# A change to a kernel

A Trainium2 kernel in raw Bass. Each change is traced through the code before it is run; then its result is given, and at the end why.

## The inputs

From the reference program:

~~~python
kernel_name = 'mk_adaln_d2_jaxref_r8_752cd1'
~~~

The reference program's inputs, by name, type and shape:

~~~text
L0_attn_x: float32 [4, 256, 256]
L0_attn_Wq: float32 [256, 2048]
L0_attn_Wk: float32 [256, 2048]
L0_attn_Wv: float32 [256, 2048]
L0_attn_Wz: float32 [256, 2048]
L0_attn_Wa: float32 [256, 16]
L0_attn_Wb: float32 [256, 16]
L0_attn_conv_q_w: float32 [2048, 4]
L0_attn_conv_k_w: float32 [2048, 4]
L0_attn_conv_v_w: float32 [2048, 4]
L0_attn_norm_w: float32 [2048]
L0_attn_Wout: float32 [2048, 256]
L0_ffn_lut: float32 [16]
L0_ffn_gate_idx: int32 [688, 256]
L0_ffn_up_idx: int32 [688, 256]
L0_ffn_down_idx: int32 [256, 688]
L0_c: float32 [4, 256]
L0_wmod: float32 [256, 1536]
L1_attn_wq_codes: float32 [256, 2048]
L1_attn_wq_scales: float32 [8, 2048]
L1_attn_bq: float32 [2048]
L1_attn_wk_codes: float32 [256, 2048]
L1_attn_wk_scales: float32 [8, 2048]
L1_attn_bk: float32 [2048]
L1_attn_wv_codes: float32 [256, 2048]
L1_attn_wv_scales: float32 [8, 2048]
L1_attn_bv: float32 [2048]
L1_attn_wo_codes: float32 [2048, 256]
L1_attn_wo_scales: float32 [64, 256]
L1_attn_bo: float32 [256]
L1_ffn_norm_w: float32 [256]
L1_ffn_gate_w: float32 [32, 256]
L1_ffn_w13: float32 [32, 256, 256]
L1_ffn_w2: float32 [32, 128, 256]
L1_ffn_shared_gate_w: float32 [256, 128]
L1_ffn_shared_up_w: float32 [256, 128]
L1_ffn_shared_down_w: float32 [128, 256]
L1_c: float32 [4, 256]
L1_wmod: float32 [256, 1536]
~~~

## The kernel

This version passes the check below. Parts that the changes do not touch are left out, as marked.

~~~python
from contextlib import ExitStack
import concourse.bass as bass
from concourse import mybir
ALU = mybir.AluOpType
ACT = mybir.ActivationFunctionType
AX = mybir.AxisListType
F32 = mybir.dt.float32
F32R = mybir.dt.float32r
I32 = mybir.dt.int32
U32 = mybir.dt.uint32
P = 128
B, S, D = 4, 256, 256
T = B * S
KC = D // P
NT = T // P
HN = NT // 2
H, HD, TAPS = 16, 128, 4
# ... lines 18 to 20 left out
INTER, LUT = 688, 16
MT = -(-INTER // P)
UPC = KC * INTER
LUTC = 2 * UPC + MT * D
# ... lines 25 to 29 left out
E, TOPK, CAP = 32, 4, 256
NE = E + 1
ROW = D + E
SLOTS = E * CAP
NOWHERE = 1 << 20
RING, WRING = 6, 4
HALF = CAP // 2
# ... lines 37 to 41 left out
LATE_NTH = {e: n for n, e in enumerate(LATE.values())}
assert sorted(LATE_NTH) == list(range(WRING + AHEAD, E))
assert LW * H == LUTC and HD == P
# ... lines 45 to 48 left out
M_ALL = 324 + KC * E
REUSED = {"moe_T": "a0_q", "moe_x_hi": "a0_k", "moe_x_lo": "a0_v", "moe_ahead": "a0_w_hi", "moe_w_hi": "a0_ssq", "moe_w_lo": "a0_ssq_s", "moe_up_0": "a0_z", "moe_up_1": "a0_S", "moe_act": "a0_A",
          "moe_silu": "a0_o", "moe_eo_0": "a0_g", "moe_eo_1": "a0_gT", "moe_down": "a0_vT", "moe_xt": "a0_v_tok",
          "moe_sh_up": "a0_rc_k", "moe_mask": "a0_rc_q", "moe_count": "a0_rqk", "moe_sum": "a0_tap_k", "moe_xt_ps": "a0_gT_sb",
# ... lines 53 to 58 stand in the diff
    ctx = ExitStack()
    slot_rows = nc.dram_tensor("slot_rows", (SLOTS, ROW), F32, kind="Internal").ap()
    out_rows = nc.dram_tensor("out_rows", (T * TOPK, D), F32, kind="Internal").ap()
    sq_rows = nc.dram_tensor("sq_rows", (P, T), F32, kind="Internal").ap()
    bands = nc.dram_tensor("bands", (2, P, BAND), F32, kind="Internal").ap()
    named = {}
    def sg(name):
        name = REUSED.get(name, name)
        if name not in named:
            named[name] = ctx.enter_context(nc.semaphore(name))
        return named[name]
    def norm(tag, step, k=KC - 1):
        order = [t for t in ("n0a", "n0b", "r0", "n1a", "n1b", "n2a", "n2b", "n3a", "n4a", "n3b", "n4b")
                 if t not in {"mean": "r0 n4a n4b", "centred": "r0 n4a n4b", "scaled": "r0 n4a n4b", "out": "r0 n4a n4b", "sq": "r0",
                              "var": "r0", "std": "n0a n0b r0 n1a n1b n2a n2b"}.get(step, "").split()]
        if step in ("centred", "sq", "scaled", "out"):
            return sg("norm_" + step), order.index(tag) * KC + k + 1
# ... lines 76 to 81 stand in the diff
        r = int(name[-1])
        return sg(name), 16 * ((-(-(E - r) // RING) if "xb" in name else 1 + -(-(len(LATE) - r) // WRING)) + 1)
    def weights_in(e):
        if e < WRING:
# ... lines 86 to 88 left out
        return sg(f"moe_w{LATE_NTH[e] % WRING}"), 16 * (LATE_NTH[e] // WRING + 2)
    def rows_back(j, n):
        return loaded_last(f"moe_xb{2 * j + n}" if j < TOPK - 1 else f"moe_w{n}")
    def scattered(e):
# ... lines 93 to 102 stand in the diff
            return psum[:, i * 512:i * 512 + n]
        x_t, h_t = sb("x_t", KC * T), sb("h_t", KC * T)
        cst, par_in = sb("cst", C_ALL), sb("par_in", M_ALL)
        G, halves, lut_w_r = twice("G", H * T, H * T + LUTC)
        lut_w = G[:, H * T:H * T + LUTC]
        nowhere, nil = sb("nowhere", ROW), sb("nil", D)
# ... lines 109 to 114 left out
        small = sb("small", 680)
        used = [0]
        def few(n):
            v = small[:, used[0]:used[0] + n]
            used[0] += n
            assert used[0] <= 640
# ... lines 121 to 130 left out
        eps5, eps6 = few(1), few(1)
        nmax, rsum, rinv = few(8), few(8), few(8)
        lut, lut_step = few(LUT), few(PAIRS)
        tok4 = few(NT)
# ... lines 135 to 147 stand in the diff
            assert o <= ARENA, o
            return v
        UW = B * (S + PAD)
        (uq, uk, uv, cq, ck, cv0, cv1, qr, kr, sqq, sqk, ze, A,
         gm0, gm1, v_tok, zo, gates, swq, swk, wh0, wh1, wz) = carve(
# ... lines 153 to 160 left out
        wl0, wl1, wz_lo, w_hi0, w_hi1, wz_hi = carve(QKV, QKV, 2 * KC * P, QKV, QKV, 2 * KC * P, base=at_w, of=arena_r)
        w_lo, w_hi = [wl0, wl1], [w_hi0, w_hi1]
        wmod = [G[:, 0:KC * 6 * D], G[:, 4 * T:4 * T + KC * 6 * D]]
        ba_sb = G[0:2 * H, 6 * T:7 * T + PAD]
        n0_c, n0_sq, n0_d = [kr, sqk], [sqq, ze], [v_tok, A]
        ln_c, ln_sq, ln_b = carve(KC * T, KC * T, T)
        lv0, lv1, lb0, lb1 = carve((PAIRS - 1) * LC, (PAIRS - 1) * LC, LC, LC)
        lut_v, lut_b0 = [lv0, lv1], [lb0.bitcast(I32), lb1.bitcast(I32)]
        lut_bits = gm0[:, 0:3 * LC]
        (hsb,) = carve(MT * 512, base=3 * UW + 3 * T)
        v_last, sgb, fc, fsq, fb = sqq, [sqq[:, 0:512], sqq[:, 512:1024]], sqk, ze, A[:, 0:T]
        rb, sq_in = swq, swk
        (wg_h,) = carve(2 * UPC, base=UPPER, of=arena_r)
        wd_h, wd_l = halves[:, 10 * T + 512:12 * T], lut_w_r[:, 2 * UPC:LUTC]
        xf = [[halves[:, 0:T], halves[:, T:2 * T]], [halves[:, 2 * T:3 * T], halves[:, 3 * T:4 * T]]]
        hsb_h = carve(*[512] * MT, base=at_w, of=arena_r)
        (hsb_l,) = carve(MT * 512, base=3 * UW + 3 * T, of=arena_r)
        in_full = (0, 1)
        split_order = [m for m in range(MT) if m not in in_full] + list(in_full)
        (wout,) = carve(H * D, base=at_w)
        gc, gsq, gb = G[:, 8 * T:9 * T], G[:, 9 * T:10 * T], G[:, 10 * T:10 * T + 512]
        QK = 2 * KC * P
        (qh0, qh1, ql0, ql1, k_h, k_l, vh0, vh1, vl0, vl1) = carve(*[T] * 10, of=arena_r)
        p0, p1 = carve(512, 512, base=10 * T)
        pt_h, pt_l = carve(4 * 512, 4 * 512, base=11 * T, of=arena_r)
        code, scl, w10, w11 = carve(QKV, QKV, QKV, QKV, base=15 * T)
        wqh0, wqh1, wql0, wql1 = carve(QK, QK, QK, QK, base=15 * T + 4 * QKV, of=arena_r)
        (wo_c,) = carve(H * D, base=15 * T + 4 * QKV + 4 * QK)
        wo_s = G[:, 12 * T:12 * T + H * D]
# ... lines 190 to 195 stand in the diff
        we = [we0, we1, we2, we3]
        moe_tiles = carve(*[2 * ROW] * RING, *[CAP] * 4, *[2 * D] * RING, T, D, base=10 * T)
        xb, moe_tiles = moe_tiles[:RING], moe_tiles[RING:]
        sgl, aa, eo = moe_tiles[0:2], moe_tiles[2:4], moe_tiles[4:4 + RING]
# ... lines 200 to 206 stand in the diff
                       E, NT * ROW, EW, base=10 * T)
        *routes, caps, xt, wsh = routes
        route = [dict(zip(names, routes[0:len(names)])), dict(zip(names, routes[len(names):]))]
        def carve_g(o, *sizes):
            v = []
            for n in sizes:
                v.append(G[:, o:o + n])
                o += n
            assert o <= H * T
            return v
        sgs, aas, y0, _, o4 = carve_g(EW, T, T, KC * T, NT * ROW, NT * TOPK * D)
# ... lines 218 to 234 left out
        def down_part(t, j):
            return t[:, j * MT * P:(j + 1) * MT * P]
# ... lines 237 to 265 left out
        def part_var_pe(pe, tag, sq, at_bank=5):
            for t in range(HN):
                for k in range(KC):
                    pe.wait_ge(*norm(tag, "sq", k))
                    i = nc.tensor.matmul(bank(at_bank)[:, t:t + P], part(sq, k)[:, t * P:t * P + P], inv_d,
                                         start=(k == 0), stop=(k == KC - 1), skip_group_check=True)
# ... lines 272 to 279 left out
        def part_centre_dve(dve, tag, n, c, at_bank=4):
            dve.wait_ge(*norm(tag, "mean"))
            for k in range(KC):
                nc.vector.tensor_tensor(part(c, k), half(x_t, k, n), bank(at_bank), ALU.subtract).then_inc(norm(tag, "centred")[0], 1)
# ... lines 284 to 299 left out
        def part_shift_dve(dve, tag, n, l, c_, w_shift, w_scale):
            for k in range(KC):
                dve.wait_ge(*norm(tag, "scaled", k))
                for b in range(2 * n, 2 * n + 2):
                    c = slice(k * T + b * S, k * T + b * S + S)
# ... lines 305 to 313 left out
        def half_mean_pe(pe, tag, n, changed):
            for k in range(KC):
                pe.wait_ge(sg("x_new"), KC * changed + k + 1)
                i = nc.tensor.matmul(bank(4), inv_d, half(x_t, k, n), start=(k == 0), stop=(k == KC - 1))
            i.then_inc(norm(tag, "mean")[0], 1)
        def half_var_pe(pe, tag, n, at_bank):
            for t in range(HN):
                for k in range(KC):
                    pe.wait_ge(*norm(tag, "sq", k))
                    c = k * T + (n * HN + t) * P
                    i = nc.tensor.matmul(bank(at_bank)[:, t:t + P], ln_sq[:, c:c + P], inv_d,
                                         start=(k == 0), stop=(k == KC - 1), skip_group_check=True)
            i.then_inc(norm(tag, "var")[0], 1)
        def half_spread_pe(pe, tag, n):
            pe.wait_ge(*norm(tag, "diag"))
            nc.tensor.matmul(bank(4), ones, half(ln_b, 0, n), start=True, stop=True).then_inc(norm(tag, "spread")[0], 1)
# ... lines 330 to 407 left out
        def is_last(h, n=H):
            return isinstance(h, int) and h == n
# ... lines 410 to 412 left out
        def _(sp):
# ... lines 414 to 439 left out
            def turn(h, hh, par, ahead):
# ... lines 441 to 456 left out
                sp.dma_start(out_rows.rearrange("(h p r) c -> h p r c", h=H, p=P)[h],
                             nil.unsqueeze(1).broadcast_to([P, T * TOPK // (H * P), D])).then_inc(sg("moe_fill"), 16)
# ... lines 459 to 487 left out
            sp.wait_ge(sg("attn_out"), 2 * KC)
            sp.dma_start(wmod[1], a["wmod1"]).then_inc(again("in_wmod1")[0], 16)
            sp.wait_ge(sg("f_u"), 2 * MT)
# ... lines 491 to 494 left out
            sp.dma_start(wo_c, a["wo_codes"]).then_inc(sg("in_wo"), 16)
# ... lines 496 to 505 left out
            sp.wait_ge(sg("attn_out"), 4 * KC)
# ... lines 507 to 512 left out
            sp.wait_ge(*at("moe_in", 16 * NT * TOPK))
# ... lines 514 to 516 left out
            def load_choice(j, parts=2):
                for wait in scattered(E - TOPK + j):
                    sp.wait_ge(*wait)
                for n in range(parts):
                    c = slice(n * NT // parts, (n + 1) * NT // parts)
                    sp.dma_start(o4.rearrange("p (t j c) -> p t j c", t=NT, j=TOPK)[:, c, j],
                                 out_rows.rearrange("(t p j) c -> p t j c", t=NT, j=TOPK)[:, c, j]).then_inc(rows_back(j, n)[0], 16)
# ... lines 524 to 551 left out
        def _(pe):
# ... lines 553 to 573 left out
            def by_halves(dst, w_h, w_l, x_h, x_l, start, stop):
                nc.tensor.matmul(dst, w_l, x_h, start=start, stop=False, skip_group_check=True)
                nc.tensor.matmul(dst, w_h, x_l, start=False, stop=False, skip_group_check=True)
                return nc.tensor.matmul(dst, w_h, x_h, start=False, stop=stop, skip_group_check=True)
# ... lines 578 to 712 left out
            for m in range(KC):
                project_out(0, m, range(15, 16)).then_inc(sg("attn_out"), 1)
# ... lines 715 to 721 left out
            project_out(1, 0, range(13, 16)).then_inc(sg("attn_out"), 1)
            project_out(1, 1, range(0, 4))
            part_spread_pe(pe, "n1a", fb)
            project_out(1, 1, range(4, 16)).then_inc(sg("attn_out"), 1)
            def gate_up(n, m):
# ... lines 727 to 730 left out
                if not full:
                    pe.wait_ge(*at("f_x_lo", KC * (n + 1)))
                    pe.wait_ge(*at("f_w_lo", f_w_hi_at(m)))
# ... lines 734 to 745 left out
            def down(n):
                pe.wait_ge(*at("f_w_lo", MT - len(in_full) + 2))
                for m in range(MT):
                    r = min(P, INTER - m * P)
                    pe.wait_ge(*at("f_h_lo", n * MT + m + 1))
# ... lines 751 to 796 left out
            def turn1(h, hh, par, st):
                old = 1 - par
                def scores(b):
# ... lines 800 to 804 left out
                    for i in range(2):
                        c = slice(b * S + i * P, b * S + i * P + P)
                        m = by_halves(bank(4 + b % 2)[:, i * S:i * S + S], q_h[old][:, c], q_l[old][:, c],
                                      k_h[:, b * S:b * S + S], k_l[:, b * S:b * S + S], True, True)
                    m.then_inc(sg("a1_S"), 1)
# ... lines 810 to 832 left out
                if 1 in st:
                    if since(h, 2):
                        pe.wait_ge(sg("a1_o_sb"), h - 1)
# ... lines 836 to 844 left out
                if 1 in st:
                    v_tiles(slot(0), par, range(3, NT)).then_inc(sg("a1_v"), 1)
                if 2 in st:
                    pe.wait_ge(sg("a1_lo"), 3 * h + 2 if 1 in st else 3 * h)
                    pe.wait_ge(sg("a1_pt_lo"), 4 * h)
                    for b in range(B):
                        for j in range(2):
                            c, t = slice((2 * b + j) * P, (2 * b + j + 1) * P), slice(b * 512 + j * S, b * 512 + j * S + S)
                            m = by_halves(slot(1)[:, b * S:b * S + S], v_h[old][:, c], v_l[old][:, c], pt_h[:, t], pt_l[:, t],
# ... lines 854 to 858 left out
            half_mean_pe(pe, "n2b", 1, 3)
# ... lines 860 to 866 left out
            v_tiles(slot(3), 0, range(HN, NT)).then_inc(sg("a1_v"), 1)
            turns1(pe, turn1)
            pe.wait_ge(sg("a1_womul"), H // 2)
            pe.wait_ge(sg("a1_o_sb"), H)
            def logits(n):
                tag = ("n3a", "n3b")[n]
# ... lines 873 to 879 left out
            def turned_rows(n):
                pe.wait_ge(sg("xr"), KC * (n + 1))
                for t in range(HN):
                    for k in range(KC):
                        c = k * T + (n * HN + t) * P
                        i = nc.tensor.transpose(bank(n + 2 * (t // 2))[:, (t % 2) * D + k * P:(t % 2) * D + k * P + P],
                                                xr[:, c:c + P], ident)
                    if t % 2:
                        i.then_inc(sg("moe_xt_ps"), 1)
            def counts_before():
                pe.wait_ge(*at("moe_mask", 1))
                for t in range(HN):
                    nc.tensor.matmul(count_at(1).rearrange("p (t e) -> p t e", e=E), ones,
                                     over_tiles(route[0]["mk"][:, t * E:t * E + E], HN),
                                     start=(t == 0), stop=False, skip_group_check=True)
            def counts(n):
                pe.wait_ge(*at("moe_mask", n + 1))
                for s in range(HN):
                    i = nc.tensor.matmul(count_at(n)[:, s * E:HN * E], ones if s else strict, route[n]["mk"][:, 0:(HN - s) * E],
                                         start=(n == 0 and s == 0), stop=(s == HN - 1), skip_group_check=True)
                i.then_inc(sg("moe_count"), 1)
# ... lines 901 to 911 left out
                for m in range(KC):
                    i = nc.tensor.matmul(bank(2 * m + n), wsh[:, 2 * D + m * P:2 * D + m * P + P], aas[:, n * 512:n * 512 + 512],
                                         start=True, stop=True)
                    i.then_inc(sg("moe_sh_down"), 1)
# ... lines 916 to 934 stand in the diff
            half_spread_pe(pe, "n3b", 1)
            shared_up(0, (1,))
            routed_half(1)
            counts_before()
            counts(1)
            turned_rows(1)
            half_spread_pe(pe, "n4b", 1)
# ... lines 942 to 949 left out
            def turn_rows(e):
# ... lines 951 to 953 left out
                for k in range(KC):
                    for r in range(2):
                        i = nc.tensor.transpose(bank(e % 2)[:, k * CAP + r * P:k * CAP + r * P + P],
                                                xb[e % RING][:, r * ROW + k * P:r * ROW + k * P + P], ident)
                i.then_inc(sg("moe_T"), 1)
            def up_e(e):
# ... lines 960 to 963 left out
                for j in range(2):
                    for k in range(KC):
                        w, c = slice(k * D + j * P, k * D + j * P + P), slice(k * CAP, (k + 1) * CAP)
                        i = by_halves(bank(2 + 2 * (e % 2) + j)[:, 0:CAP], w_h[e % 2][:, w], w_l[e % 2][:, w],
# ... lines 968 to 991 left out
            for b in range(B):
                for m in range(KC):
                    nc.tensor.matmul(bank(KC * b + m, S), over[0:E, m * P:m * P + P], wov_t[0:E, b * S:b * S + S],
                                     start=True, stop=False, skip_group_check=True)
            def choice(t, j):
                for m in range(KC):
                    o = (t * TOPK + j) * D + m * P
                    i = nc.tensor.matmul(bank(KC * (t // 2) + m)[:, (t % 2) * P:(t % 2) * P + P], o4[:, o:o + P],
                                         diag3[:, t * P:t * P + P] if j else ident,
                                         start=False, stop=(j == 3), skip_group_check=True)
# ... lines 1002 to 1010 left out
        def _(act):
# ... lines 1012 to 1016 left out
            def copy_ba():
                act.wait_ge(sg("ba_ps"), 1)
                nc.scalar.activation(ba_sb[:, 0:T], psum[0:2 * H, 4 * 512:4 * 512 + T], ACT.Copy).then_inc(sg("ba_sb"), 1)
# ... lines 1020 to 1022 left out
            def upper0(h, hh, par):
# ... lines 1024 to 1026 left out
                nc.scalar.activation(w_hi[par], wh[par][:, 0:QKV], ACT.Copy).then_inc(sg("a0_w_hi"), 1)
            def silu_and_tap(h, w, s, dst):
# ... lines 1029 to 1041 left out
                nc.scalar.activation(by_batch(dst), by_batch(u[s])[:, :, 0:S], ACT.Copy,
# ... lines 1043 to 1055 left out
            def turn(h, hh, par, st, zq):
                if 3 in st:
# ... lines 1058 to 1068 left out
                    nc.scalar.activation(v_tok, G[:, bass.ds(h * T - KC * T, T)], ACT.Square).then_inc(sg("a0_sqo"), 1)
                if 4 in st:
                    upper0(h + 1, hh + par, 1 - par)
                if 1 in st:
                    if par == 0:
                        act.wait_ge(sg("a0_wz"), 32 * (hh + 1))
                        nc.scalar.activation(wz_hi, wz, ACT.Copy).then_inc(sg("a0_wz_hi"), 1)
# ... lines 1076 to 1122 left out
            for n in range(2):
                for k in range(KC):
                    act.wait_ge(*norm(("n0a", "n0b")[n], "out", k))
                    nc.scalar.activation(half(hh_h, k, n), half(h_t, k, n), ACT.Copy).then_inc(sg("in_hi"), 1)
# ... lines 1127 to 1133 left out
            nc.scalar.activation(rb, psum[:, 4 * 512:4 * 512 + T], ACT.Copy).then_inc(sg("rms_sb"), 1)
# ... lines 1135 to 1140 left out
            def upper_x(n):
                for k in range(KC):
                    act.wait_ge(*norm(("n1a", "n1b")[n], "out", k))
                    nc.scalar.activation(part(xf[n][0], k), half(h_t, k, n), ACT.Copy).then_inc(sg("f_x_hi"), 1)
            def upper_gate_up(m):
                act.wait_ge(sg("lut_done"), -(-2 * UPC // LC))
                act.wait_ge(sg("a0_sq_rows"), 16 * H)
                nc.scalar.activation(up_tile(wg_h, m), up_tile(lut_w, m), ACT.Copy).then_inc(sg("f_w_hi"), 1)
            def upper_down():
                act.wait_ge(sg("lut_done"), LCH)
                act.wait_ge(sg("attn_out"), 2 * KC)
                for j in range(2):
                    nc.scalar.activation(down_part(wd_h, j), down_part(lut_w[:, 2 * UPC:LUTC], j), ACT.Copy).then_inc(sg("f_w_hi"), 1)
            def upper_h(n, m):
                r = min(P, INTER - m * P)
                act.wait_ge(sg("f_h"), n * MT + m + 1)
                nc.scalar.activation(hsb_h[m][0:r, :], hsb[0:r, m * 512:m * 512 + 512], ACT.Copy).then_inc(sg("f_h_hi"), 1)
# ... lines 1158 to 1161 left out
            def silu_f(n, m):
                r, s = min(P, INTER - m * P), n * MT + m
# ... lines 1164 to 1167 left out
            def upper_in(n):
                for k in range(KC):
                    act.wait_ge(*norm(("n2a", "n2b")[n], "out", k))
                    nc.scalar.activation(half(g_h, k, n), half(h_t, k, n), ACT.Copy).then_inc(sg("in_hi"), 1)
            def upper_w1(h, par):
                act.wait_ge(sg("a1_wmul"), h + 1)
                nc.scalar.activation(w1_h[par], w1[par][:, 0:QK], ACT.Copy).then_inc(sg("a1_w_hi"), 1)
# ... lines 1175 to 1201 left out
            for m in range(3, MT):
                silu_f(1, m)
                upper_h(1, m - 1)
            upper_h(1, MT - 1)
# ... lines 1206 to 1209 left out
            def turn1(h, hh, par, st):
# ... lines 1211 to 1223 left out
                def pt_upper(b):
                    act.wait_ge(sg("a1_T"), 4 * (h - 1) + b + 1)
                    nc.scalar.activation(pt_h[:, b * 512:b * 512 + 512], bank(6 + b % 2), ACT.Copy).then_inc(sg("a1_pt_hi"), 1)
# ... lines 1227 to 1246 left out
                    pt_upper(3)
                if 1 in st:
                    act.wait_ge(sg("a1_v"), h + 1)
# ... lines 1250 to 1255 stand in the diff
                        .then_inc(sg("xr"), 1)
                half_std_act(act, ("n4a", "n4b")[n], n, 5, eps6)
                act.wait_ge(*at("moe_shifted", n + 1))
                nc.scalar.activation(route[n]["ex"], route[n]["lg"], ACT.Exp).then_inc(sg("moe_exp"), 1)
                for i in range(2):
                    act.wait_ge(*at("moe_xt_ps", 2 * n + i + 1))
                    for j in range(2):
                        t = n * HN + 2 * i + j
                        m = nc.scalar.activation(xt[:, t * ROW:t * ROW + D], bank(n + 2 * i)[:, j * D:j * D + D], ACT.Copy,
# ... lines 1265 to 1269 left out
            for n in range(2):
                half_square_act(act, ("n3a", "n3b")[n], ln_c, n, (("n3a", "n3b")[n], "centred"))
                half_std_act(act, ("n3a", "n3b")[n], n, 5, eps5)
                half_square_act(act, ("n4a", "n4b")[n], h_t, n, (("n3a", "n3b")[n], "out"))
# ... lines 1274 to 1277 left out
            nc.scalar.activation(wov_t[0:E, :], psum[0:E, 6 * 512:6 * 512 + T], ACT.Copy).then_inc(sg("moe_wov_sb"), 1)
            def rows_e(e):
# ... lines 1280 to 1282 left out
                nc.scalar.activation(x_h[e % 2], bank(e % 2), ACT.Copy).then_inc(sg("moe_x_hi"), 1)
            def weights_e(e):
# ... lines 1285 to 1287 left out
                nc.scalar.activation(w_h[e % 2], we_of(e)[:, 0:2 * D], ACT.Copy).then_inc(sg("moe_w_hi"), 1)
            def silu_e(e):
# ... lines 1290 to 1292 left out
                nc.scalar.activation(sgl[e % 2], bank(2 + 2 * (e % 2))[:, 0:CAP], ACT.Silu).then_inc(sg("moe_silu"), 1)
# ... lines 1294 to 1298 left out
            for e in range(E):
# ... lines 1300 to 1304 left out
                if e % 2:
# ... lines 1306 to 1309 left out
                    nc.scalar.activation(eo[e % RING], bank(7), ACT.Copy).then_inc(sg("moe_eo_1"), 1)
# ... lines 1311 to 1314 left out
            for t in range(NT):
                o = t * TOPK * D
                act.wait_ge(*rows_back(0, t // HN))
                nc.scalar.activation(o4[:, o:o + D], o4[:, o:o + D], ACT.Copy, scale=w4[:, t * TOPK:t * TOPK + 1])\
                    .then_inc(sg("moe_scaled"), 1)
        @block.vector
        def _(dve):
            def modulation(l, at_bank, ws, ps, base):
                n = KC * B
                done, c = sg("mod"), slice(ws[0] * n, (ws[-1] + 1) * n)
                dve.wait_ge(sg("mod_ps"), ps)
                nc.vector.tensor_copy(mod[l][:, c], bank(at_bank)[:, c]).then_inc(done, 1)
                dve.wait_ge(done, base + 1)
                for w in ws:
                    g = slice(w * n, w * n + n)
# ... lines 1330 to 1335 left out
                dve.wait_ge(done, base + 2)
                if GA in ws:
                    for w in (GA, GB):
                        g = slice(w * n, w * n + n)
                        i = nc.vector.tensor_tensor(mabs[:, g], mabs[:, g], mod[l][:, g], ALU.max)
                    i.then_inc(done, 1)
                    dve.wait_ge(done, base + 3)
                    for w in (GA, GB):
                        g = slice(w * n, w * n + n)
                        i = nc.vector.scalar_tensor_tensor(mod[l][:, g], msgn[:, g], -1.0, mabs[:, g], ALU.add, ALU.mult)
                    i.then_inc(done, 1)
                    dve.wait_ge(done, base + 4)
            def lower0(h, par):
                dve.wait_ge(sg("a0_w_hi"), h + 1)
                nc.vector.tensor_tensor(w_lo[par], wh[par][:, 0:QKV], w_hi[par].bitcast(F32), ALU.subtract)\
                    .then_inc(sg("a0_w_lo"), 1)
            def lower_n0(n):
                for k in range(KC):
                    dve.wait_ge(sg("in_hi"), KC * n + k + 1)
                    nc.vector.tensor_tensor(half(hh_l, k, n), half(h_t, k, n), half(hh_h, k, n).bitcast(F32), ALU.subtract)\
# ... lines 1356 to 1433 left out
            def turn(h, hh, par, st, zq):
# ... lines 1435 to 1453 left out
                if 3 in st:
                    dve.wait_ge(sg("a0_on"), h - 1)
                    z = sz[1 - zq][par]
                    nc.vector.tensor_tensor(z, G[:, bass.ds((h - 2) * T, T)], z, ALU.mult).then_inc(sg("a0_g"), 1)
# ... lines 1458 to 1472 left out
                if 1 in st:
                    if par == 0:
                        dve.wait_ge(sg("a0_wz_hi"), hh + 1)
                        nc.vector.tensor_tensor(wz_lo, wz, wz_hi.bitcast(F32), ALU.subtract).then_inc(sg("a0_wz_lo"), 1)
# ... lines 1477 to 1502 left out
            def attn_half(n):
                dve.wait_ge(sg("rms_sb"), 1)
                for k in range(KC):
                    dve.wait_ge(sg("attn_out"), KC * n + k + 1)
# ... lines 1507 to 1515 left out
            def product_f(n, m):
                r, s = min(P, INTER - m * P), n * MT + m
# ... lines 1518 to 1521 left out
            def lower_in(n):
                for k in range(KC):
                    dve.wait_ge(sg("in_hi"), KC * (n + 2) + k + 1)
                    nc.vector.tensor_tensor(half(g_l, k, n), half(h_t, k, n), half(g_h, k, n).bitcast(F32), ALU.subtract)\
                        .then_inc(sg("in_lo"), 1)
            def lower_x(n):
                for k in range(KC):
                    dve.wait_ge(*at("f_x_hi", KC * n + k + 1))
                    nc.vector.tensor_tensor(part(xf[n][1], k), half(h_t, k, n), part(xf[n][0], k).bitcast(F32), ALU.subtract)\
                        .then_inc(sg("f_x_lo"), 1)
            def lower_gate_up(m):
                dve.wait_ge(*at("f_w_hi", f_w_hi_at(m)))
                if m in in_full:
                    dve.wait_ge(sg("f_u"), m + 1)
                nc.vector.tensor_tensor(up_tile(lut_w_r, m), up_tile(lut_w, m), up_tile(wg_h, m).bitcast(F32), ALU.subtract)\
                    .then_inc(sg("f_w_lo"), 1)
            def lower_down():
                for j in range(2):
                    dve.wait_ge(*at("f_w_hi", MT - len(in_full) + j + 1))
                    nc.vector.tensor_tensor(down_part(wd_l, j), down_part(lut_w[:, 2 * UPC:LUTC], j), down_part(wd_h, j).bitcast(F32),
                                            ALU.subtract).then_inc(sg("f_w_lo"), 1)
            def lower_h(n, m):
                r, c = min(P, INTER - m * P), slice(m * 512, m * 512 + 512)
                dve.wait_ge(*at("f_h_hi", n * MT + m + 1))
                nc.vector.tensor_tensor(hsb_l[0:r, c], hsb[0:r, c], hsb_h[m][0:r, :].bitcast(F32), ALU.subtract)\
# ... lines 1547 to 1613 left out
            lower_in(0)
            ffn_half(1)
            part_centre_dve(dve, "n2b", 1, gc)
            part_stat_dve(dve, "n2b", 1)
# ... lines 1618 to 1623 stand in the diff
                    n = 4 * (h - 1) + b
                    m = nmax[:, 2 * b:2 * b + 2]
                    dve.wait_ge(sg("a1_S"), n + 1)
                    nc.vector.tensor_reduce(m, by_tile(bank(4 + b % 2), S), AX.X, ALU.max).then_inc(sg("a1_max"), 1)
# ... lines 1628 to 1638 left out
                def lower(n, dst, src, upper, bias=None):
                    dve.wait_ge(sg("a1_hi"), 3 * h + n)
                    if bias is None:
                        m = nc.vector.tensor_tensor(dst, src, upper.bitcast(F32), ALU.subtract)
                    else:
                        m = nc.vector.scalar_tensor_tensor(dst, src, par_in[:, bass.ds(M_BQKV + bias, 1)], upper.bitcast(F32),
                                                           ALU.add, ALU.subtract)
                    m.then_inc(sg("a1_lo"), 1)
                def pt_lower(b):
                    c = slice(b * 512, b * 512 + 512)
                    dve.wait_ge(sg("a1_pt_hi"), 4 * (h - 1) + b + 1)
                    nc.vector.tensor_tensor(pt_l[:, c], bank(6 + b % 2), pt_h[:, c].bitcast(F32), ALU.subtract)\
# ... lines 1651 to 1665 left out
                if 1 in st:
                    lower(2, k_l, slot(1), k_h, H + h)
                if 2 in st:
                    pt_lower(2)
# ... lines 1670 to 1681 stand in the diff
                    i = nc.vector.tensor_tensor(ga_bo[:, k * B + b:k * B + b + 1], mod[1][:, c:c + 1],
                                                par_in[:, M_BO + k:M_BO + k + 1], ALU.mult)
            i.then_inc(sg("mod"), 1)
            nc.vector.tensor_scalar(tok4, tok_id, float(TOPK), None, ALU.mult)
            nc.vector.tensor_scalar(caps, iota_e, float(CAP), None, ALU.mult)
# ... lines 1687 to 1689 left out
            dve.wait_ge(sg("mod"), 11)
            for k in range(KC):
                for b in range(B):
                    c = slice(k * T + b * S, k * T + b * S + S)
# ... lines 1694 to 1699 stand in the diff
                ins.then_inc(link, 1)
                dve.wait_ge(link, step[0])
            def normed_half(n):
                for k in range(KC):
                    dve.wait_ge(sg("attn_out"), 2 * KC + KC * n + k + 1)
                    for b in range(2 * n, 2 * n + 2):
                        c = slice(k * T + b * S, k * T + b * S + S)
# ... lines 1707 to 1710 left out
                half_norm_dve(dve, ("n3a", "n3b")[n], n, 1, SB_, CB)
            def scaled_half(n):
                dve.wait_ge(*at("moe_xt_ps", 2 * n + 2))
                half_diag_dve(dve, ("n4a", "n4b")[n], n, scale4)
                for k in range(KC):
                    nc.vector.tensor_tensor(half(xr, k, n), half(xr, k, n), bank(4), ALU.mult).then_inc(sg("xrn"), 1)
            def chosen_half(n):
                r = route[n]
                mk = by_tile(r["mk"], E)
                eq4, prod4 = (r[v].rearrange("p (j t e) -> p j t e", j=TOPK, e=E) for v in ("eq", "prod"))
                mine = by_tile(r["mif"], 8)[:, :, 0:TOPK]
                less = r["less"].rearrange("p (t j i) -> p t j i", j=TOPK, i=TOPK)
                nth = by_tile(r["nth"], TOPK)
# ... lines 1724 to 1733 left out
                done(nc.vector.tensor_tensor(eq4, iota_e.unsqueeze(1).unsqueeze(1).broadcast_to([P, TOPK, HN, E]),
                                             mine.rearrange("p t j -> p j t").unsqueeze(3).broadcast_to([P, TOPK, HN, E]), ALU.is_equal))
                nc.vector.tensor_reduce(mk, eq4.rearrange("p j t e -> p t e j"), AX.X, ALU.add).then_inc(sg("moe_mask"), 1)
                nc.vector.tensor_tensor(by_tile(r["lg"], E), by_tile(here, E), over_cols(by_tile(r["m8"], 8)[:, :, 0], E), ALU.subtract)
                done(nc.vector.tensor_tensor(less, mine.unsqueeze(2).broadcast_to([P, HN, TOPK, TOPK]),
                                             mine.unsqueeze(3).broadcast_to([P, HN, TOPK, TOPK]), ALU.is_lt))
                done(nc.vector.tensor_reduce(nth, less, AX.X, ALU.add))
                half_rstd_dve(dve, ("n4a", "n4b")[n], n, scale4)
                nc.vector.tensor_tensor(by_tile(r["lg"], E), by_tile(r["lg"], E), over_cols(scale4[:, n * HN:(n + 1) * HN], E), ALU.mult)\
                    .then_inc(sg("moe_shifted"), 1)
                done(nc.vector.tensor_tensor(prod4, eq4, nth.rearrange("p t j -> p j t").unsqueeze(3).broadcast_to([P, TOPK, HN, E]),
# ... lines 1745 to 1749 left out
            def placed_half(n):
                r, here = route[n], count_at(n)
                eq4, prod4 = (r[v].rearrange("p (j t e) -> p j t e", j=TOPK, e=E) for v in ("eq", "prod"))
                dve.wait_ge(*at("moe_count", n + 1))
                done(nc.vector.tensor_tensor(by_tile(r["val"], E), by_tile(here, E), over_tiles(caps, HN), ALU.add))
                done(nc.vector.tensor_scalar(r["rank"], here, float(CAP), float(NOWHERE), ALU.is_ge, ALU.mult))
                done(nc.vector.tensor_tensor(r["val"], r["val"], r["rank"], ALU.add))
                done(nc.vector.tensor_tensor(prod4, eq4, by_tile(r["val"], E).unsqueeze(1).broadcast_to([P, TOPK, HN, E]), ALU.mult))
                done(nc.vector.tensor_reduce(r["slot_f"].rearrange("p (j t) -> p j t", j=TOPK), prod4, AX.X, ALU.add))
                nc.vector.tensor_copy(r["slot_i"].bitcast(I32), r["slot_f"]).then_inc(sg("moe_slot"), 1)
            def weighed_half(n):
                r = route[n]
                ex, w4h = by_tile(r["ex"], E), by_tile(w4[:, n * HN * TOPK:(n + 1) * HN * TOPK], TOPK)
                less = r["less"].rearrange("p (t j i) -> p t j i", j=TOPK, i=TOPK)
                nth, m8v = by_tile(r["nth"], TOPK), by_tile(r["m8"], 8)[:, :, 0:TOPK]
# ... lines 1765 to 1772 left out
                done(nc.vector.tensor_tensor(less, nth.unsqueeze(2).broadcast_to([P, HN, TOPK, TOPK]),
                                             iota_e[:, 0:TOPK].unsqueeze(1).unsqueeze(3).broadcast_to([P, HN, TOPK, TOPK]), ALU.is_equal))
                done(nc.vector.tensor_tensor(less, less, m8v.unsqueeze(2).broadcast_to([P, HN, TOPK, TOPK]), ALU.mult))
                done(nc.vector.tensor_reduce(w4h, less, AX.X, ALU.add))
                nc.vector.scalar_tensor_tensor(r["far"], count_at(n), float(CAP), r["ex"], ALU.is_ge, ALU.mult).then_inc(sg("moe_wov"), 1)
# ... lines 1778 to 1799 left out
            def rows_e(e):
# ... lines 1801 to 1803 left out
                nc.vector.tensor_tensor(x_l[e % 2], bank(e % 2), x_h[e % 2].bitcast(F32), ALU.subtract).then_inc(sg("moe_x_lo"), 1)
            def weights_e(e):
# ... lines 1806 to 1808 left out
                nc.vector.tensor_tensor(w_l[e % 2], we_of(e)[:, 0:2 * D], w_h[e % 2].bitcast(F32), ALU.subtract)\
                    .then_inc(sg("moe_w_lo"), 1)
            def act_e(e):
# ... lines 1812 to 1815 left out
                nc.vector.tensor_tensor(aa[e % 2], bank(3 + 2 * (e % 2))[:, 0:CAP], sgl[e % 2], ALU.mult)\
# ... lines 1817 to 1868 left out
        def _(pool):
# ... lines 1870 to 1904 left out
            def weights(h, par):
                pool.wait_ge(sg("a1_code"), 80 * (h + 1))
                if since(h, 2):
                    pool.wait_ge(sg("a1_v"), h - 1)
# ... lines 1909 to 1920 left out
            def weights_out(p):
                c = bass.ds(p * 2 * D, 2 * D)
                nc.gpsimd.tensor_tensor(wo_c[:, c], wo_c[:, c], wo_s[:, c], ALU.mult).then_inc(sg("a1_womul"), 1)
# ... lines 1924 to 2019 left out
~~~

## The check

Each version is built for the chip and then run in the instruction-level simulator with its race detector on. The run must end, and the outputs must be finite and agree with the reference within bounds. A version can fail by a data race, a semaphore race, a deadlock, NaN or inf, wrong values, a read of memory that it has not written, or a refusal by the build. The simulator fills memory that was never written with NaN and refuses most reads of bytes that still belong to an earlier tile. The race detector takes semaphore waits and drains, with what follows from them, as order. Queue order serves between TensorE's matmuls and transposes, except in the row-tile case below; on another engine it does not order a compute instruction's write after an earlier compute instruction's read, whatever the distance. It also counts as data races, when nothing orders them, two engines on one PSUM bank and 32-partition quadrant, reads included; two matmuls from different row tiles of one tiling mode into one bank and quadrant; and two Pool instructions in which different Q7 cores both read or both write the same 16 partitions, the cores being counted from each operand's start partition. A wait on an engine's compute instruction covers its earlier compute instructions. Most reads of SBUF or PSUM bytes last written under another tensor's name are refused, padding included.

## Change 1, to the kernel above

~~~diff
--- before.py
+++ after.py
@@ -53,6 +53,7 @@
           "moe_sh_down": "a0_sqo", "moe_y0": "a0_silu_q", "moe_wov": "a0_silu_k", "moe_slot": "a0_silu_v",
           "moe_dst": "a0_silu_z", "f_w_hi": "a0_tap_q", "f_w_lo": "a0_rs_q", "f_x_hi": "a0_rs_k", "f_x_lo": "a0_on_lo",
           "f_h_hi": "a0_sq_k", "moe_scaled": "a0_sq_q"}
+OUT_AGAIN = {"o_hi": ("f_w_hi", MT + 2), "o_lo": ("f_w_lo", MT + 2), "o_used": ("f_x_hi", 2 * KC)}
 AGAIN = {"in_idx_b": ("in_x", 32), "in_idx_c": ("in_c", 48), "in_wout_a": ("in_wmod0", 32), "in_wmod1": ("in_wout_b", 32),
          "in_sq": ("in_wmod0b", 32)}
 def build(nc, a, out, b_rows, code_rows):
@@ -76,6 +77,9 @@
         return sg("norm_" + step), order.index(tag) + 1
     def at(name, n):
         return sg(name), n + (H if name in REUSED else 0)
+    def of_out(name, n):
+        sem, base = at(*OUT_AGAIN[name])
+        return sem, base + n
     def again(name):
         return sg(AGAIN[name][0]), AGAIN[name][1]
     def loaded_last(name):
@@ -93,10 +97,10 @@
         return [(sg(f"moe_sc{r}"), 32 * ((e - r) // RING + 1)) for r in range(RING)]
     def sb(name, cols, dt=F32):
         return ctx.enter_context(nc.sbuf_tensor(name, [P, cols], dt))[:, :]
-    def twice(name, first, cols):
-        with nc.sbuf_tensor(name, [P, cols], F32) as t:
+    def twice(name, *ends):
+        with nc.sbuf_tensor(name, [P, ends[-1]], F32) as t:
             plain = t[:, :]
-        return plain, sb(name + "_r", first, F32R), sb(name + "_s", cols - first, F32R)
+        return plain, *[sb(f"{name}_r{i}", e - b, F32R) for i, (b, e) in enumerate(zip((0, *ends), ends))]
     with ctx:
         psum = ctx.enter_context(nc.psum_tensor("psum", [P, 8 * 512], F32))[:, :]
         def bank(i, n=512):
@@ -135,13 +139,16 @@
         std, scale4, gate_rms = few(NT), few(NT), few(KC * E)
         ARENA = 24832
         UPPER = 3 * (B * (S + PAD)) + 9 * T + TAPS + 3 * BAND
-        arena, *arena_r = twice("arena", UPPER, ARENA)
+        ends = (5 * T, UPPER, 20 * T, ARENA)
+        arena, *arena_r = twice("arena", *ends)
         def carve(*sizes, base=0, of=arena):
             o, v = base, []
             for n in sizes:
                 if of is not arena:
-                    assert o + n <= UPPER or o >= UPPER
-                    v.append(arena_r[0][:, o:o + n] if o < UPPER else arena_r[1][:, o - UPPER:o - UPPER + n])
+                    i = sum(o >= e for e in ends)
+                    b = (0, *ends)[i]
+                    assert o + n <= ends[i], (o, n)
+                    v.append(arena_r[i][:, o - b:o - b + n])
                 else:
                     v.append(of[:, o:o + n])
                 o += n
@@ -190,6 +197,14 @@
         hh_h, hh_l = lut_w_r[:, 0:KC * T], lut_w_r[:, KC * T:2 * KC * T]
         g_h, g_l = halves[:, 0:KC * T], halves[:, KC * T:2 * KC * T]
         OS = 2 * KC
+        OH = 3 * H // 4
+        wo_h = halves[:, 0:OH * D]
+        (wo_l,) = carve(OH * D, base=20 * T - OH * D, of=arena_r)
+        o_hi = [*carve(*[512] * 10, of=arena_r), halves[:, OH * D:OH * D + 512], halves[:, OH * D + 512:OH * D + T]]
+        OH2 = (OH, 7)
+        o_slot = (range(OH), (1, 3, 5, 7, 9, 10, 11))
+        def o_part(t, h, n):
+            return t[:, (OS + h) * T + n * 512:(OS + h) * T + n * 512 + 512]
         q_h, q_l, v_h, v_l = [qh0, qh1], [ql0, ql1], [vh0, vh1], [vl0, vl1]
         prob, w1, w1_h, w1_l = [p0, p1], [w10, w11], [wqh0, wqh1], [wql0, wql1]
         (xr, we0, we1, we2, we3) = carve(KC * T, EW, EW, EW, EW, base=5 * T)
@@ -200,7 +215,7 @@
         wov_t, over = moe_tiles[4 + RING:]
         at_x = 10 * T + RING * 2 * ROW + 4 * CAP + RING * 2 * D + T + D
         w4, place = carve(NT * TOPK, 2 * E, base=at_x)
-        e_halves = carve(*[2 * CAP] * 4, *[2 * D] * 4, base=at_x + NT * TOPK + 2 * E, of=arena_r)
+        e_halves = carve(*[2 * CAP] * 4, *[2 * D] * 4, base=20 * T, of=arena_r)
         x_h, x_l, w_h, w_l = e_halves[0:2], e_halves[2:4], e_halves[4:6], e_halves[6:8]
         names = ("eq", "prod", "lg", "ex", "mk", "rank", "val", "far", "m8", "mi", "mif", "slot_f", "slot_i", "mx", "sm", "less", "nth")
         routes = carve(*[TOPK * HN * E, TOPK * HN * E, *[HN * E] * 6, HN * 8, HN * 8, HN * 8, HN * TOPK, HN * TOPK, HN, HN, HN * TOPK * TOPK, HN * TOPK] * 2,
@@ -916,19 +931,25 @@
             def routed_half(n):
                 logits(n)
                 half_var_pe(pe, ("n4a", "n4b")[n], n, 5)
-            first_half = {3: lambda: half_mean_pe(pe, "n3a", 0, 4), 7: lambda: half_var_pe(pe, "n3a", 0, 5),
-                          11: lambda: half_spread_pe(pe, "n3a", 0), 15: lambda: routed_half(0), 19: lambda: turned_rows(0),
-                          23: lambda: counts(0), 28: lambda: half_spread_pe(pe, "n4a", 0)}
+            first_half = {4: lambda: half_mean_pe(pe, "n3a", 0, 4), 9: lambda: half_var_pe(pe, "n3a", 0, 5),
+                          14: lambda: half_spread_pe(pe, "n3a", 0), 20: lambda: routed_half(0), 25: lambda: turned_rows(0),
+                          29: lambda: counts(0), 31: lambda: half_spread_pe(pe, "n4a", 0)}
             for n in range(2):
-                for m in range(KC):
-                    for h in range(H):
-                        i = nc.tensor.matmul(bank(2 * m + n), wo_c[:, h * D + m * P:h * D + m * P + P],
-                                             G[:, (OS + h) * T + n * 512:(OS + h) * T + n * 512 + 512],
-                                             start=(h == 0), stop=(h == H - 1))
-                        if h == H - 1:
-                            i.then_inc(sg("attn_out"), 1)
-                        if n and m * H + h in first_half:
-                            first_half[m * H + h]()
+                for h in range(H):
+                    if h < OH2[n]:
+                        pe.wait_ge(*of_out("o_lo", KC + 1 + n * OH + h + 1))
+                    for m in range(KC):
+                        c = slice(h * D + m * P, h * D + m * P + P)
+                        if h < OH2[n]:
+                            i = by_halves(bank(2 * m + n), wo_h[:, c], wo_l[:, c], o_hi[o_slot[n][h]], o_part(halves, h, n), h == 0, False)
+                            if n == 0 and m == KC - 1:
+                                i.then_inc(of_out("o_used", 0)[0], 1)
+                        else:
+                            i = nc.tensor.matmul(bank(2 * m + n), wo_c[:, c], o_part(G, h, n), start=False, stop=(h == H - 1), skip_group_check=True)
+                            if h == H - 1:
+                                i.then_inc(sg("attn_out"), 1)
+                        if n and KC * h + m in first_half:
+                            first_half[KC * h + m]()
             half_mean_pe(pe, "n3b", 1, 5)
             shared_up(0, (0,))
             half_var_pe(pe, "n3b", 1, 5)
@@ -1250,6 +1271,18 @@
                     nc.scalar.activation(v_h[par], slot(0) if since(h, 1) else slot(3), ACT.Copy).then_inc(sg("a1_hi"), 1)
             turn1(0, 0, 0, (1,))
             turns1(act, turn1)
+            act.wait_ge(sg("a1_v"), H)
+            act.wait_ge(sg("a1_womul"), H // 2)
+            for p in range(KC + 1):
+                nc.scalar.activation(wo_h[:, p * T:(p + 1) * T], wo_c[:, p * T:(p + 1) * T], ACT.Copy).then_inc(of_out("o_hi", 0)[0], 1)
+            act.wait_ge(sg("a1_S"), 4 * H)
+            for n in range(2):
+                for h in range(OH2[n]):
+                    if n:
+                        act.wait_ge(*of_out("o_used", o_slot[n][h] + 1))
+                    else:
+                        act.wait_ge(sg("a1_o_sb"), h + 1)
+                    nc.scalar.activation(o_hi[o_slot[n][h]], o_part(G, h, n), ACT.Copy).then_inc(of_out("o_hi", 0)[0], 1)
             def rows_half(n):
                 for k in range(KC):
                     nc.scalar.activation(half(xr, k, n), half(h_t, k, n), ACT.Copy, scale=par_in[:, M_RMS + k:M_RMS + k + 1])\
@@ -1618,6 +1651,10 @@
             part_diag_dve(dve, "n2b", 1, gb)
             part_modulate_dve(dve, "n2b", 1, 1, gc, SA, CA)
             lower_in(1)
+            def out_lower(n, h):
+                dve.wait_ge(*of_out("o_hi", KC + 1 + n * OH + h + 1))
+                nc.vector.tensor_tensor(o_part(halves, h, n), o_part(G, h, n), o_hi[o_slot[n][h]].bitcast(F32), ALU.subtract)\
+                    .then_inc(of_out("o_lo", 0)[0], 1)
             def turn1(h, hh, par, st):
                 old = 1 - par
                 def peak(b):
@@ -1670,12 +1707,20 @@
                     pt_lower(3)
                 if 1 in st:
                     lower(3, v_l[par], slot(0) if since(h, 1) else slot(3), v_h[par])
+                if is_last(h):
+                    for p in range(KC + 1):
+                        dve.wait_ge(*of_out("o_hi", p + 1))
+                        nc.vector.tensor_tensor(wo_l[:, p * T:(p + 1) * T], wo_c[:, p * T:(p + 1) * T],
+                                                wo_h[:, p * T:(p + 1) * T].bitcast(F32), ALU.subtract).then_inc(of_out("o_lo", 0)[0], 1)
+                    out_lower(0, 0)
                 if 2 in st:
                     dve.wait_ge(sg("a1_o"), h)
                     nc.vector.tensor_scalar(G[:, bass.ds((h + OS - 1) * T, T)], slot(1), par_in[:, bass.ds(M_BQKV + 2 * H + h - 1, 1)],
                                             None, ALU.add).then_inc(sg("a1_o_sb"), 1)
             turn1(0, 0, 0, (1,))
             turns1(dve, turn1)
+            for h in range(1, OH):
+                out_lower(0, h)
             for k in range(KC):
                 for b in range(B):
                     c = (GA * KC + k) * B + b
@@ -1694,6 +1739,8 @@
                     i = nc.vector.tensor_scalar(x_t[:, c], x_t[:, c], ga_bo[:, k * B + b:k * B + b + 1], None, ALU.add)
             i.then_inc(sg("mod"), 1)
             dve.wait_ge(sg("mod"), 12)
+            for h in range(OH2[1]):
+                out_lower(1, h)
             link, step = sg("moe_link"), [0]
             def done(ins):
                 step[0] += 1
~~~

### Trace

1. The diff, hunk by hunk.
 - `OUT_AGAIN` and `of_out` continue the counts of `f_w_hi`, `f_w_lo` and `f_x_hi`.
 - `twice` takes several ends. The arena's F32R view is split at 5T, UPPER, 20T and ARENA, and `carve` asserts one segment per piece.
 - New views: `wo_h` (G columns 0 to 3072), `wo_l` (arena 17408 to 20480), twelve `o_hi` slots, `OH2`, `o_slot`, `o_part`.
 - `e_halves` moves to 20T.
 - PE: the output projection becomes head-outer and split for h < 12 (n=0) and h < 7 (n=1); the `first_half` keys change.
 - ACT: three copies into `wo_h`, then 12 + 7 copies into `o_hi`.
 - DVE: `out_lower`, the `wo_l` writes in the last turn, and two `out_lower` loops.

2. Sizes. T=1024, KC=2, H=16, MT=6, D=256, so OH=12. `wo_c` starts at 15T+4·QKV+4·QK. With QKV=768 that is 20480 = 20T, and it ends at 24576. `e_halves` takes 4·512+4·512 = 4096 from 20T, ending at 24576, under 24832. `wqh0` to `wql1` occupy 18432 to 20480 and stop at the boundary. The ten T-sized views meet 5T exactly between `k_h` and `k_l`. `at_w`, PAD and BAND are defined in left-out lines, so the `at_w` pieces cannot be tested against the new assert; no printed number contradicts it.

3. Semaphore bases. Do earlier increments match `MT + 2` and `2 * KC`? `upper_gate_up` gives 6 and `upper_down` 2, so 8; the lower side likewise gives 6 + 2. `f_x_hi` gets 2 per half, so 4. `at` adds H=16. ACT still increments `o_hi` and DVE `o_lo`. For `o_used` the incrementer moves from ACT to PE. ACT's four increments precede DVE's `f_x_lo`, which PE waited for in `gate_up`, so the two sets are ordered. The counts close.

4. Wait values. ACT raises `o_hi` by 3, then 12, then 7. DVE waits 3+n·12+h+1: first 4, middle (0,6) 10, last (1,6) 22, the total. PE waits the same numbers on `o_lo`, also 22 at the end. PE raises `o_used` at m=1 for each n=0 head, 12 in all. ACT waits slot+1: slot 1 waits 2, slot 11 waits 12. Every target is reachable.

5. Does the last turn deadlock? DVE waits `o_hi` up to 4 before its sixteenth `a1_o_sb`. ACT's first four copies need `a1_v` 16, `a1_womul` 8, `a1_S` 64 and `a1_o_sb` 1, none being that sixteenth increment. ACT heads up to 11 need `a1_o_sb` 12, from earlier turns. PE waits `a1_o_sb` H, which DVE reaches after `out_lower(0, 0)`. ACT's n=1 copies need PE's n=0 loop, which needs only `out_lower(0, h)`. This relies on `is_last` seeing the Python integer 16; `turns1` is left out. No cycle appears in the printed waits.

6. What lay under the new buffers? `wo_h` and slots 10 and 11 cover `g_h` and `g_l`; their PE readers finish before `a1_v` reaches 16. `wo_l` covers parts of `w10` and `w11` and all of `wqh0` to `wql1`. PE reads of these end with `a1_v` 16, ACT's own reads precede its `o_hi` increment, and Pool's lower reads feed PE work behind that count. DVE waits `o_hi` before writing `wo_l`, which orders all of them. Slots 0 to 9 cover `q` and `k_h`; `a1_S` 64 means all sixteen heads' scores have been computed. DVE's reads of the uppers precede those scores. These closures rest on semaphores rather than queue order.

7. Are the bytes written under the right name? ACT reads G-named outputs after `a1_o_sb`. DVE reads G before writing `halves` over the same columns, after `o_hi`. PE then reads `halves`, `wo_l`, `wo_h` and `o_hi` under their F32R names. Heads 12 to 15 (n=0) and 7 to 15 (n=1) read G and `wo_c`, never overwritten there. Columns reach (4+15)·1024+1024 = 20480, within 20672.

8. `ln_c`, `ln_sq` and `ln_b` sit at arena 0 to 5T, over `o_hi`. Do half 0's norms overwrite slots PE still reads? Half 0 takes columns 0, 1024, 2048, 3072 and 4096, each 512 wide: slots 0, 2, 4, 6 and 8. The n=1 heads use slots 1, 3, 5, 7, 9, 10, 11. Even slots were last read in the n=0 loop, before `attn_out`, which DVE waits for. Half 1 takes the odd slots only after the last `attn_out`. Disjoint, by design of `o_slot`.

9. Slot reuse: ACT overwrites slot s after `o_used` s+1. PE's read came after `o_lo`, so DVE's read is covered too.

10. `w4` and `place` lie at 19072 to 19168, inside `wo_l` columns 1664 to 1760, head 6. With n=1, head 6 is read at positions 12 and 13. `w4` is written in `weighed_half(0)`, which uses `count_at(0)`, filled at position 29; a wait on that PE count covers the earlier reads. The writer of `place` is left out. Routes start at 10T and take 4016+32+2304+EW; with EW=768 they end at 17360, below `wo_l`.

11. PSUM. n=0 accumulates in banks 0 and 2, n=1 in 1 and 3; each bank has one group, opened at h=0 only. The Trainium skill's PSUM page puts `first_mm` clearing per 2 KiB bank and quadrant, so opening two banks together is harmless. During n=1 the printed helpers use banks 4, 5 and, for `turned_rows(0)`, 0 and 2. The bank of `logits` is left out.

12. The new order of `attn_out`: for n=1 both increments now come at positions 30 and 31. Could DVE need one before `counts(0)` at 29? The old order put both `counts(0)` and the n4a spread before the final increment, so `chosen_half(0)` already preceded `normed_half(1)`. Keys 4, 9, 14, 20, 25, 29 and 31 all occur.

13. Left-out SP lines could load something into G's low columns early; the printed `attn_out` wait of 4·KC precedes the late loads, and it now also follows all `wo_h` reads.

14. Weighing: values are hi/lo products with three terms, as in the other projections, so accuracy should hold. The riskiest access is `o_hi` under the norm scratch, closed by the odd slots of `o_slot` with `o_used`. Remaining doubt lies in left-out loads and the `at_w` assert. The forecast is a pass.

Verdict before the run: it passes the check (chance of passing: 77 in 100).

### Result

The version passed the check.

## Why change 1 passed

A near version failed with a data race:

~~~text
RaceCondition: Single-core race (core 0)
WRITE(arena) without proper synchronization with prior op READ(arena_r0) which is PE instruction #3972, but this WRITE is only synchronized with PE instructions through #3969.
Prior Instruction I-2874 :  PE Matmult out=[dt.float32@psum_set+1536:[[4096, 128], [1, 512]]] in=[dt.float32r@arena_r0_set+1024:[[5120, 128], [1, 512]], dt.float32r@G_r0_set+640:[[16384, 128], [1, 128]]] start_tensor_calc=False stop_tensor_calc=False tile_size=(128, 128) tile_position=(0, 0) 
[cut]
~~~

From that version to this one:

~~~diff
--- before.py
+++ after.py
@@ -202,4 +202,6 @@
         (wo_l,) = carve(OH * D, base=20 * T - OH * D, of=arena_r)
         o_hi = [*carve(*[512] * 10, of=arena_r), halves[:, OH * D:OH * D + 512], halves[:, OH * D + 512:OH * D + T]]
+        OH2 = (OH, 7)
+        o_slot = (range(OH), (1, 3, 5, 7, 9, 10, 11))
         def o_part(t, h, n):
             return t[:, (OS + h) * T + n * 512:(OS + h) * T + n * 512 + 512]
@@ -935,10 +937,10 @@
             for n in range(2):
                 for h in range(H):
-                    if h < OH:
+                    if h < OH2[n]:
                         pe.wait_ge(*of_out("o_lo", KC + 1 + n * OH + h + 1))
                     for m in range(KC):
                         c = slice(h * D + m * P, h * D + m * P + P)
-                        if h < OH:
-                            i = by_halves(bank(2 * m + n), wo_h[:, c], wo_l[:, c], o_hi[h], o_part(halves, h, n), h == 0, False)
+                        if h < OH2[n]:
+                            i = by_halves(bank(2 * m + n), wo_h[:, c], wo_l[:, c], o_hi[o_slot[n][h]], o_part(halves, h, n), h == 0, False)
                             if n == 0 and m == KC - 1:
                                 i.then_inc(of_out("o_used", 0)[0], 1)
@@ -1276,10 +1278,10 @@
             act.wait_ge(sg("a1_S"), 4 * H)
             for n in range(2):
-                for h in range(OH):
+                for h in range(OH2[n]):
                     if n:
-                        act.wait_ge(*of_out("o_used", h + 1))
+                        act.wait_ge(*of_out("o_used", o_slot[n][h] + 1))
                     else:
                         act.wait_ge(sg("a1_o_sb"), h + 1)
-                    nc.scalar.activation(o_hi[h], o_part(G, h, n), ACT.Copy).then_inc(of_out("o_hi", 0)[0], 1)
+                    nc.scalar.activation(o_hi[o_slot[n][h]], o_part(G, h, n), ACT.Copy).then_inc(of_out("o_hi", 0)[0], 1)
             def rows_half(n):
                 for k in range(KC):
@@ -1652,5 +1654,5 @@
             def out_lower(n, h):
                 dve.wait_ge(*of_out("o_hi", KC + 1 + n * OH + h + 1))
-                nc.vector.tensor_tensor(o_part(halves, h, n), o_part(G, h, n), o_hi[h].bitcast(F32), ALU.subtract)\
+                nc.vector.tensor_tensor(o_part(halves, h, n), o_part(G, h, n), o_hi[o_slot[n][h]].bitcast(F32), ALU.subtract)\
                     .then_inc(of_out("o_lo", 0)[0], 1)
             def turn1(h, hh, par, st):
@@ -1738,5 +1740,5 @@
             i.then_inc(sg("mod"), 1)
             dve.wait_ge(sg("mod"), 12)
-            for h in range(OH):
+            for h in range(OH2[1]):
                 out_lower(1, h)
             link, step = sg("moe_link"), [0]
~~~

The weak place is the `o_hi` slots, which share arena columns 0 to 5T with the norm scratch `ln_c`, `ln_sq`, `ln_b`. `first_half` calls `half_mean_pe` for "n3a" at key 4, after head 2, m=0 of n=1. The norm work on DVE and ACT may then begin to write half 0 of the scratch: columns 0, 1024, 2048, 3072 and 4096, each 512 wide, which are slots 0, 2, 4, 6 and 8. PE is still multiplying n=1 heads. `o_slot = (range(OH), (1, 3, 5, 7, 9, 10, 11))` keeps those heads in the odd slots and in two slots of `halves`.

The near version indexed `o_hi[h]` for twelve heads. Its message shows a PE read of arena_r0+1024 (slot 2) and G_r0+640 (head 2, m=1), writing psum+1536 (bank 3, so n=1). That is the last product of `by_halves` after key 4. #3972 is three instructions past #3969, which fits the mean's last matmul followed by three products. The writer is likely the centring of `ln_c`, k=1, at column 1024; the message cuts it off.

The deciding rule is from the check and the message: a wait on a PE instruction covers earlier PE instructions, not later ones. Limiting n=1 to `OH2[1]` = 7 heads fits the seven free slots.

On a chip. No chip run of this version is shown, and a pass in the simulator leaves that open.

The trace in hindsight. The forecast was right. Step 8 decided it: it mapped half 0 of the norm scratch to slots 0, 2, 4, 6 and 8 and found the n=1 heads elsewhere, and the overlap it ruled out is the near version's fault; step 9 closed slot reuse.

Step 6 is false in "covers parts of w10 and w11": with the step-2 value QKV=768, `w11` is 17664 to 18432, wholly inside `wo_l` (17408 to 20480); only `w10` is partly covered. Its closure through `a1_v` is unaffected. Step 14 is too broad in "values are hi/lo products with three terms": heads 12 to 15 (n=0) and 7 to 15 (n=1) stay plain matmuls of `G` with `wo_c`, as step 7 says.

QKV=768 in step 2 and `EW`=768 in step 10 were assumed from left-out lines. Steps 5, 11 and 13 also leaned on unseen lines: `turns1`, the banks of `logits` and of `count_at` (step 11 lists the printed helpers' banks without that of `counts(0)`) and SP's loads. The pass settles these and the `at_w` assert for the check.

To carry over. When operand buffers are placed under another phase's scratch and that phase's work is interleaved into the loop reading them, map each scratch half to buffer slots and check that the loop reads no such slot after the instruction whose increment releases the scratch writer.
